# A change to a kernel

A Trainium2 kernel in raw Bass. Each change is traced through the code before it is run; then its result is given, and at the end why.

## The inputs

From the reference program:

~~~python
kernel_name = 'mk_adj_preln_d1_adj_512_b7adfb'
_drawn_inputs = setup_inputs
def setup_inputs(seed: int = 0):
    np.random.seed(seed)
    _w = jnp.asarray
    def _rec_inputs():
        import jax
        import jax.numpy as jnp
        _gk = jax.random.key(seed)
        x = -0.0002928 + 1 * jax.random.normal(jax.random.fold_in(_gk, 1), (2708, 512), jnp.float32)
        _a = jax.random.bernoulli(jax.random.fold_in(_gk, 2), 0.0118168, (2708, 2708))
        _a = jnp.logical_or(_a, jnp.swapaxes(_a, -1, -2))
        _a = jnp.logical_or(_a, jnp.eye(2708, dtype=bool))
        _af = _a.astype(jnp.float32)
        _af = _af * jax.random.uniform(jax.random.fold_in(_gk, 3), (2708, 2708), jnp.float32, 0.05, 1)
        adj = _af
        return x, adj
    x, adj = _rec_inputs()
    def _L0_gnn_setup():
        import jax, jax.numpy as jnp
        import numpy as np
        N, NFEAT, NHID = (8192, 512, 1024)
        def _gc(x, adj, W, b):
            return adj @ (x @ W) + b
        key = jax.random.key(seed)
        ks = jax.random.split(key, 8)
        def glorot(k, shape):
            bound = 1.0 / np.sqrt(shape[0])
            return jax.random.uniform(k, shape, jnp.float32, -bound, bound)
        return {'x': jax.random.normal(ks[0], (N, NFEAT), jnp.float32), 'adj': jax.random.uniform(ks[1], (N, N), jnp.float32), 'W1': glorot(ks[2], (NFEAT, NHID)), 'b1': glorot(ks[3], (NHID,)), 'W2': glorot(ks[4], (NHID, NHID)), 'b2': glorot(ks[5], (NHID,)), 'W3': glorot(ks[6], (NHID, NFEAT)), 'b3': glorot(ks[7], (NFEAT,))}
    _L0_gnn_all = _L0_gnn_setup()
    _L0_gnn_in = {k: v for k, v in _L0_gnn_all.items() if k in ('W1', 'b1', 'W2', 'b2', 'W3', 'b3', )}
    del _L0_gnn_all
    return {
        "x": x,
        "adj": adj,
        "L0_gnn_W1": _L0_gnn_in["W1"],
        "L0_gnn_b1": _L0_gnn_in["b1"],
        "L0_gnn_W2": _L0_gnn_in["W2"],
        "L0_gnn_b2": _L0_gnn_in["b2"],
        "L0_gnn_W3": _L0_gnn_in["W3"],
        "L0_gnn_b3": _L0_gnn_in["b3"],
    }
def setup_inputs(seed=0):
    import zlib
    import numpy as np
    out = dict(_drawn_inputs(seed))
    spreads = {}
    factors = {'L0_gnn_b1': 29.652, 'L0_gnn_b2': 200.0, 'L0_gnn_b3': 200.0}
    for name, (base, spread) in spreads.items():
        noise = np.random.default_rng([zlib.crc32(name.encode()), seed]).standard_normal(out[name].shape)
        drawn = base * np.exp(spread * noise) if base else spread * noise
        out[name] = jnp.asarray(drawn.astype(out[name].dtype))
    for name, factor in factors.items():
        out[name] = (out[name] * factor).astype(out[name].dtype)
    return out
~~~

## The kernel

This version passes the check below. Parts that the changes do not touch are left out, as marked.

~~~python
from contextlib import ExitStack
import concourse.bass as bass
from concourse import mybir
F32 = mybir.dt.float32
F32R = mybir.dt.float32r
ALU = mybir.AluOpType
ACT = mybir.ActivationFunctionType
P = 128
BANK = 512
EPS = 1e-5
STEP = 32
PAIRS = 10
FULL = 21
SHORT = 21
ORDER = (1, 2, 3, 4, 5, 6, 0, 7, 8, 9)
EARLY = 8
BLOCKS = [b for t in ORDER for b in (t, t + PAIRS)] + [20, SHORT]
WIDTH = (512, 512, 330)
# ... lines 19 to 25 stand in the diff
W2_PLACE = {X11: 0, X12: 1, S3: 2, S1: 3, X22: 4, S2: 5, S4: 6}
RING = 5
# ... lines 28 to 33 stand in the diff
INNER = 5
class Tile:
# ... lines 36 to 41 stand in the diff
    def __init__(self, phase, chunk, part, banks):
        self.phase, self.chunk, self.part, self.banks = phase, chunk, part, banks
        self.tiles, self.tail, self.left = [], None, None
        self.inner = None
        self.block = None
        self.done = []
        self.before = []
        self.free_drained = self.free_copied = None
class Plan:
    def __init__(self):
        self.steps, self.groups = [], []
        self.cuts = self.raws = self.slots = self.tails = 0
        self.raw_user = [None] * RAW
        self.done = self.drained = self.copied = self.stat = self.relu = self.comb = self.final = 0
        self.used = 0
        self.slot_user = [None] * RING
# ... lines 58 to 64 left out
            self.pending.pop(0)[1]()
    def later(self, cuts, emit):
# ... lines 67 to 73 stand in the diff
        before = self.raw_user[j.raw % RAW]
# ... lines 75 to 80 stand in the diff
            user = self.slot_user[j.slot % RING]
            j.place_freed = user.freed if user else None
            self.slot_user[j.slot % RING] = j
        self.steps.append(("cut", j))
        return j
# ... lines 86 to 95 left out
        assert buf not in self.owed
# ... lines 97 to 126 left out
class Pass1Tile:
    def __init__(self, kind, cut):
        self.kind, self.cut, self.ready = kind, cut, cut + 1
        self.raw = self.raw_freed = self.pair_freed = self.slot = None
        self.freed = self.place_freed = None
        self.chunk = self.block = self.n = self.k = self.col = self.a = None
# ... lines 133 to 140 stand in the diff
        tiles.append(j)
        return j
    def take_raw(j):
        nonlocal raws
        j.raw = raws
        raws += 1
        before = raw_user[j.raw % RAW1]
# ... lines 148 to 153 left out
        j.raw_count = raw_counts[j.raw % RAW1]
    xs = []
    def take_x(block):
        q = tile("x")
        q.block, q.q = block, len(xs)
        xs.append(q)
        steps.append(("cut", q))
        return q
# ... lines 162 to 183 stand in the diff
                k.chunk, k.block, k.n, k.a, k.raw, k.slot = c, b, n, 1, j.raw, j.slot
                k.raw_count = j.raw_count
                k.partner = j
# ... lines 187 to 207 left out
def plan_main():
    p = Plan()
    p.done = 8 * CHUNKS
    p.drained = p.copied = 4 * CHUNKS
# ... lines 212 to 219 left out
    def h1_phase(lag):
        def emit(g, j):
            def go():
# ... lines 223 to 237 left out
                else:
                    p.stationary("h1", b - PAIRS, X12, turn, side)
                    p.comb += 4
                    p.steps.append(("combine", ("h1", b - PAIRS, turn, p.stat, p.comb - 4)))
            return go
# ... lines 243 to 249 stand in the diff
            p.emit_due()
            p.later(lag if b != SHORT else LAG, emit(g, j))
# ... lines 252 to 260 left out
        for part in range(7):
# ... lines 262 to 311 left out
        part, c = g.part, g.chunk
        p.count_drains(g, range(4), 2 if part == 4 else 1)
        bufs = busy = None
        if part in (1, 4):
# ... lines 316 to 365 left out
    def drain_w2(g, ms):
        part = g.part
# ... lines 368 to 370 left out
                  6: [("e", m) for m in ms]}.get(part)
        needs = {0: [("e", m) for m in ms], 1: [("e", 4 + m) for m in ms], 3: [("e", 4 + m) for m in ms],
# ... lines 373 to 379 stand in the diff
            p.owed |= set(finals)
            def relu():
# ... lines 382 to 391 left out
    def w3_phase(lag):
# ... lines 393 to 455 left out
        w2_end = p.cuts
        for j, b in enumerate(BLOCKS):
# ... lines 458 to 464 stand in the diff
                p.emit_due()
            due = max(p.cuts + (lag if b != SHORT else LAG), w2_end + 11 + j)
# ... lines 467 to 497 left out
    def drain3(g):
        part = g.part
# ... lines 500 to 504 left out
        for where, half, side, last in {1: [(4, 0, 0, 1)], None: [(6, 1, 1, 4), (2, 0, 1, 5)],
                                        4: [(0, 1, 0, 6)]}.get(part, []):
# ... lines 507 to 509 left out
        if finals:
            number = g.free_drained
# ... lines 512 to 524 left out
def gcn_kernel(nc, x, xT, adjT, W1, W2, W3, b1, b2T, b3T, outT, TS, P1, P2, HS, W2S, T2, H2):
    N, F = x.shape
    H = W1.shape[1]
    TAIL = N % P
# ... lines 529 to 535 stand in the diff
    groups = plan.groups
    base = nc.sbuf_base + (-nc.sbuf_base) % 64
    def place(name, shape, dtype, offset):
        size = 4
        for n in shape[1:]:
            size *= n
        assert base + offset + size <= nc.sbuf_usable_end, (name, base + offset + size - nc.sbuf_usable_end)
        return nc.alloc_sbuf_tensor_at(name, shape, dtype, offset=base + offset)
# ... lines 544 to 546 left out
    after_still = FULL * 2 * F * 4
    rep = place("rep", [P, F], F32, after_still)
    b1_rows = place("b1_rows", [P, H], F32, after_still)
    W1c = place("W1c", [P, KF, 2, H], F32R, after_still + 4 * H)
    raw1_at = after_still + 4 * H + KF * 2 * H * 4
    raw1 = place("raw1", [P, RAW1, 2, BANK], F32, raw1_at)
# ... lines 553 to 561 left out
    rep2 = place("rep2", [P, H], F32, left_at + 12 * H)
# ... lines 563 to 567 left out
    S = place("S", [P, PAIRS, 7, 2, QUARTER], F32R, 0)
# ... lines 569 to 573 left out
    raw = place("raw", [P, RAW, BANK], F32, raw_at)
    ring_at = raw_at + RAW * BANK * 4
    ring = place("ring", [P, RING, 2, BANK], F32R, ring_at)
    made = place("made", [P, 2, 4, BANK], F32, ring_at)
# ... lines 578 to 583 stand in the diff
    parts = place("parts", [P, 8, BANK], F32, z)
    prep = place("prep", [P, 4, F], F32, z + 8 * BANK * 4)
    pair3 = place("pair3", [P, 3, F], F32, z)
# ... lines 587 to 589 left out
    rep3 = place("rep3", [P, F], F32, tail_at + BANK * 4)
# ... lines 591 to 599 left out
    def e(i, c=0):
        return parts[:, i, 0:WIDTH[c]]
# ... lines 602 to 610 stand in the diff
    def stage_uses(s, chunks):
        return len([i for i in range(8 * chunks) if i % STAGES == s])
    with ExitStack() as ctx:
        def sem(name):
            return ctx.enter_context(nc.semaphore(name))
# ... lines 616 to 631 stand in the diff
        shift_done = sem("shift_done")
# ... lines 633 to 637 left out
        lo1_done = sem("lo1_done")
# ... lines 639 to 642 left out
        raw_in = [sem(f"raw_in{r}") for r in range(RAW)]
# ... lines 644 to 649 left out
        group_done = sem("group_done")
        drained = sem("drained")
# ... lines 652 to 661 left out
        e_stored = [sem(f"e_stored{i}") for i in range(8)]
# ... lines 663 to 665 left out
        prep_in = [sem(f"prep_in{i}") for i in range(4)]
        prep_done = sem("prep_done")
        prep_out = [sem(f"prep_out{i}") for i in range(4)]
        finished = sem("finished")
        block = ctx.enter_context(nc.Block())
        def stored_sem(buf):
            return {"e": e_stored, "g": g_stored, "u": u_stored, "v": v_stored}[buf[0]][buf[1]]
# ... lines 673 to 675 left out
        def x_tile(q):
            return (rep[0:REP, :], slice(0, REP)) if q.block == SHORT else (xin[:, q.block, 1, :], slice(0, P))
        def x_column(n, which):
            rows = slice(0, REP if xs1[n].block == SHORT else P)
# ... lines 680 to 686 stand in the diff
            src = raw[:, j.raw % RAW, :]
# ... lines 688 to 693 left out
            if j.kind == "w3w":
# ... lines 695 to 701 stand in the diff
        def stationary(a):
            phase, pair, part = a[0:3]
            if phase == "h1":
# ... lines 705 to 721 left out
        pass3_groups = [g for g in groups if g.phase == "pass3"]
        kept = [16 * len([t for t in range(PAIRS) if t % PAIR_BUFS == i]) for i in range(PAIR_BUFS)]
        @block.sync
        def _(sp):
# ... lines 726 to 732 stand in the diff
                sp.dma_start(xin[:, b, 1, :], x[b * P:(b + 1) * P, :]).then_inc(x_in[b], 16)
            def store_made(i):
# ... lines 735 to 737 left out
                sp.dma_start(TS[t, :, :, within(c)], made[:, i % 2, :, 0:WIDTH[c]]).then_inc(made_stored[i % 2], 16)
# ... lines 739 to 790 left out
            def load(j):
# ... lines 792 to 794 left out
                if j.kind == "h1":
                    need = columns_chunk(j.block) + 1
                    if need > seen["p1"]:
                        for s in range(STAGES):
# ... lines 799 to 807 stand in the diff
                        for buf, value in at["h2", need].items():
# ... lines 809 to 817 stand in the diff
                    sp.dma_start(raw[:, r, 0:WIDTH[j.chunk]], adjT[b * P:(b + 1) * P, columns(a, j.chunk)]) \
                        .then_inc(raw_in[r], 16)
# ... lines 820 to 846 left out
                elif j.kind == "w3w":
                    sp.dma_start(raw[:, r, :], W3[j.k * P:(j.k + 1) * P, :]).then_inc(raw_in[r], 16)
                elif j.kind == "p2" and j.part in DIRECT:
                    k, a = DIRECT[j.part]
                    if ("p2", j.chunk) not in seen:
                        seen["p2", j.chunk] = 1
                        for buf, value in at["p2", j.chunk].items():
                            sp.wait_ge(stored_sem(buf), value)
# ... lines 855 to 862 stand in the diff
                if kind == "cut":
                    load(a)
                elif kind == "tail":
                    n, c, half, _ = a.tail
                    if n > 1:
                        sp.wait_ge(tail_lo, n - 1)
                    else:
                        sp.wait_ge(lo1_done, tails1[-1].cut + 1)
# ... lines 871 to 876 stand in the diff
        def _(act):
            act.wait_ge(rep_zeroed, 1)
            act.activation(spread[0:1, 0:1], rep[0:1, 0:1], ACT.Sqrt).then_inc(table_loaded, 1)
            def root(n):
                act.wait_ge(shift_done, 2 * (n + 1))
                act.activation(x_column(n, "root"), x_column(n, "v"), ACT.Sqrt).then_inc(root_done, 1)
            def centre(n):
                tile, rows = x_tile(xs1[n])
                act.activation(tile, tile, ACT.Relu, bias=x_column(n, "-mean")).then_inc(centred, 1)
            def cut1(j):
                w = WIDTH[j.chunk] if j.chunk is not None else None
                if j.kind == "x":
# ... lines 889 to 892 left out
                    hi = still_tail1[rows, :] if j.block == SHORT else still[:, j.block, 0, :]
# ... lines 894 to 902 stand in the diff
                    if j.chunk > 0:
# ... lines 904 to 909 stand in the diff
                else:
                    if j.a == 0:
                        act.wait_ge(first_half_in, 16)
                    else:
                        act.wait_ge(raw1_in[j.raw % RAW1], j.raw_count)
                    if j.place_freed:
# ... lines 916 to 927 stand in the diff
                elif j.slot == 0:
                    for i in range(2):
                        act.wait_ge(made_stored[i], 16 * made_total // 2)
                elif j.slot == RING - 1:
                    act.wait_ge(group_done, 8 * CHUNKS)
# ... lines 933 to 945 left out
            for kind, j in steps1:
# ... lines 947 to 953 left out
                for m in range(KF):
                    for a in range(2):
                        i = 8 * c + 2 * m + a
                        s = i % STAGES
                        if a == 0:
                            if i >= STAGES:
                                act.wait_ge(stage_stored[s], 16 * (i // STAGES))
                            act.wait_ge(group_done, i + 1)
                            act.copy(stage(s)[:, 0:WIDTH[c]], ps[:, 2 * m, 0:WIDTH[c]]).then_inc(copied, 1)
# ... lines 963 to 969 stand in the diff
                    if a not in first_cuts:
                        cut(a)
                elif kind == "tail":
                    n, c = a.tail[0:2]
                    act.wait_ge(tail_in, 48 * n)
                    act.wait_ge(group_done, a.tail[3])
# ... lines 976 to 979 left out
                elif kind == "block" and a[0].phase == "h1":
                    g, turn, side, number, n = a
# ... lines 982 to 997 left out
                elif kind == "stat":
                    phase, pair, part = a[0:3]
# ... lines 1000 to 1002 left out
                    else:
                        if pair >= EARLY and part == X11 or pair == 20:
                            act.wait_ge(group_done, w3_groups[-1].done[-1])
                        if part in (S1, S2, S3, S4) and pair < PAIRS:
                            act.wait_ge(combined, plan.comb_of["w3", pair, part])
                        else:
                            b = pair + PAIRS if part in (X12, X22) and pair < PAIRS else pair
# ... lines 1010 to 1030 stand in the diff
                    c = g.chunk
                    if g.phase == "pass2":
                        for m in range(KF):
                            act.wait_ge(group_done, g.done[m])
                            act.copy(U[:, m, within(c)], ps[:, g.banks[m], 0:WIDTH[c]]).then_inc(copied, 1)
# ... lines 1036 to 1044 left out
                elif kind == "relu":
                    g, ms, finals, number, n = a
# ... lines 1047 to 1052 left out
                elif kind == "store" and a[0].phase == "pass2":
                    g, bufs, number = a
# ... lines 1055 to 1058 left out
                    for m, buf in enumerate(bufs):
                        src = {"e": e(buf[1], c), "u": U[:, m, within(c)], "v": V[:, m, within(c)]}[buf[0]]
                        act.dma_start(P2[side * KF + m, :, columns(half, c)], src).then_inc(stored_sem(buf), 16)
                elif kind == "store" and a[0].phase == "w2":
                    g, ms, finals, n = a
                    half = 0 if g.part in (1, 5) else 1
                    act.wait_ge(relu_done, n)
# ... lines 1066 to 1072 stand in the diff
                    side = 0 if g.part in (1, 6) else 1
                    if g.part == 1:
                        act.wait_ge(finished, plan.final_of[g.chunk, 1])
                    else:
# ... lines 1077 to 1082 stand in the diff
        def _(dve):
            dve.memset(rep[:, :], 0.0).then_inc(rep_zeroed, 1)
            dve.memset(raw_tail[:, :, :], 0.0).then_inc(zeroed, 1)
            def statistics(n):
                tile, rows = x_tile(xs1[n])
                if xs1[n].block == SHORT:
                    dve.wait_ge(rep_in, 48)
                else:
                    dve.wait_ge(x_in[xs1[n].block], 16)
                half = 6 * (n % 2)
                dve.bn_stats(stats[rows, half:half + 6], tile).then_inc(stats_done, 1)
                dve.wait_ge(stats_done, n + 1)
                dve.bn_aggr(moments[rows, 2 * n:2 * n + 2], stats[rows, half:half + 6]).then_inc(moments_done, 1)
                if n == 0:
                    dve.wait_ge(table_loaded, 1)
                dve.wait_ge(moments_done, n + 1)
                dve.tensor_scalar(x_column(n, "v"), moments[rows, 2 * n + 1:2 * n + 2], EPS, None, ALU.add) \
                    .then_inc(shift_done, 1)
                dve.tensor_scalar(x_column(n, "-mean"), moments[rows, 2 * n:2 * n + 1], -1.0, None, ALU.mult) \
                    .then_inc(shift_done, 1)
            def inverse(n):
                v, r, vrr, step, scale = (x_column(n, k) for k in ("v", "r", "vrr", "step", "scale"))
                dve.wait_ge(root_done, n + 1)
                dve.reciprocal(r, x_column(n, "root")).then_inc(inverse_done, 1)
                dve.wait_ge(inverse_done, n + 1)
                dve.tensor_scalar(vrr, v, r, r, ALU.mult, ALU.mult).then_inc(newton_done, 1)
                dve.wait_ge(newton_done, 3 * n + 1)
                dve.tensor_scalar(step, vrr, -0.5, 1.5, ALU.mult, ALU.add).then_inc(newton_done, 1)
                dve.wait_ge(newton_done, 3 * n + 2)
                dve.tensor_tensor(scale, step, r, ALU.mult).then_inc(newton_done, 1)
            def cut1(j):
                w = WIDTH[j.chunk] if j.chunk is not None else None
                if j.a == 0:
                    statistics(0)
# ... lines 1117 to 1125 stand in the diff
                            inverse(n + 1)
                dve.wait_ge(hi1_done, j.cut + 1)
                if j.kind == "x":
# ... lines 1129 to 1136 left out
                    else:
                        dve.scalar_tensor_tensor(still[:, j.block, 1, :], xin[:, j.block, 1, :],
                                                 x_column(n, "scale"),
                                                 still[:, j.block, 0, :].bitcast(F32), ALU.mult, ALU.subtract) \
                            .then_inc(lo1_done, 1)
                elif j.kind == "tail":
                    rows = slice(2 * STEP, REP)
                    dve.tensor_tensor(slot_tail1[rows, :, 0:w], raw_tail[rows, :, 0:w],
                                      slot_tail1[rows, :, 0:w].bitcast(F32), ALU.subtract).then_inc(lo1_done, 1)
                elif j.kind == "weight":
                    cols = slice(j.col * F, (j.col + 1) * F)
# ... lines 1148 to 1160 stand in the diff
                dve.tensor_tensor(lo, src, hi.bitcast(F32), ALU.subtract).then_inc(lo_done, 1)
            for kind, j in steps1:
# ... lines 1163 to 1176 left out
            for kind, a in steps:
# ... lines 1178 to 1187 left out
                elif kind == "block" and a[0].phase == "h1":
                    g, turn, side, number, n = a
# ... lines 1190 to 1196 left out
                    for half in range(2):
                        cols = slice(half * F, (half + 1) * F)
                        dve.wait_ge(group_done, g.done[half])
                        dve.tensor_tensor(pair_buf[:, i, side, cols], ps[:, g.banks[half], :], b1_rows[:, cols],
                                          ALU.add).then_inc(drained, 1)
                elif kind == "stat":
                    dve.wait_ge(stat_hi, a[-1])
                    hi, lo, src = stationary(a)
                    dve.tensor_tensor(lo, src, hi.bitcast(F32), ALU.subtract).then_inc(stat_lo, 1)
# ... lines 1206 to 1224 stand in the diff
                        dve.wait_ge(short_hi, 1)
                        dve.scalar_tensor_tensor(still_tail2[rows, :], rep2[rows, :], 0.0,
# ... lines 1227 to 1232 left out
                elif kind == "drain" and a[0].part != 0 and a[0].phase == "pass2":
                    g, bufs, busy, number = a
# ... lines 1235 to 1322 left out
        def _(pool):
            def make(i):
# ... lines 1325 to 1327 left out
                Y11, Y12 = (raw1[:, a.raw % RAW1, k, 0:w] for k in range(2))
                Y21, Y22 = (raw1[:, b.raw % RAW1, k, 0:w] for k in range(2))
# ... lines 1330 to 1335 stand in the diff
                pool.tensor_tensor(T1_, Y12, Y11, ALU.subtract).then_inc(made_done, 1)
                pool.wait_ge(raw1_in[b.raw % RAW1], b.raw_count)
                pool.tensor_tensor(T3_, Y22, Y12, ALU.subtract).then_inc(made_done, 1)
                pool.wait_ge(made_done, 4 * i + 1)
                pool.tensor_tensor(T2_, Y22, T1_, ALU.subtract).then_inc(made_done, 1)
                pool.wait_ge(made_done, 4 * i + 3)
                pool.tensor_tensor(T4_, Y21, T2_, ALU.subtract).then_inc(made_done, 1)
# ... lines 1343 to 1375 left out
            def prep_load(i, src, dst):
                if state["out"][i]:
                    pool.wait_ge(prep_out[i], state["out"][i])
                pool.dma_start(dst, src).then_inc(prep_in[i], 16)
                state["in"][i] += 16
            def prep_store(i, dst, src):
                pool.dma_start(dst, src).then_inc(prep_out[i], 16)
                state["out"][i] += 16
            def prep_w2(q):
# ... lines 1385 to 1399 left out
                pool.wait_ge(prep_in[2], state["in"][2])
                pool.wait_ge(prep_done, n + 3)
                pool.tensor_tensor(x12, x12, x11, ALU.subtract).then_inc(prep_done, 1)
                prep_store(0, W2S[H1_PLACE[S2], q, :, :], x11)
                pool.wait_ge(prep_done, n + 4)
                prep_store(2, W2S[H1_PLACE[S4], q, :, :], x12)
# ... lines 1406 to 1431 stand in the diff
            for i in range(PAIR_BUFS):
                pool.wait_ge(sums_stored[i], 2 * kept[i])
            for q in range(KF):
                prep_w2(q)
            for c in range(CHUNKS):
                for buf, value in at["p2", c].items():
                    pool.wait_ge(stored_sem(buf), value)
# ... lines 1439 to 1450 left out
            for kind, a in steps:
# ... lines 1452 to 1465 left out
                for m in range(2):
                    i = (turn - 2 + m) % 4
                    pool.wait_ge(prep_in[i], got[i])
                    tile = e(where + m, c)
                    pool.tensor_tensor(tile, tile, prep[:, i, 0:WIDTH[c]], ALU.add).then_inc(finished, 1)
        @block.tensor
        def _(pe):
            def three(out, st_hi, st_lo, mv_hi, mv_lo, start, stop=False):
# ... lines 1474 to 1483 stand in the diff
                        pe.wait_ge(lo1_done, tails1[c].ready)
                    order = [(m, a) for m in range(KF) for a in range(2)]
                    if j.a == 0:
                        order = [(m, a) for a in range(2) for m in range(KF)]
                    for m, a in order:
                        cols = slice(m * P, (m + 1) * P)
                        bank = 2 * m + a
                        if j.a == 0 and (m, a) == (0, 1):
                            pe.wait_ge(lo1_done, j.partner.ready)
                        if j.n == 0 and c > 0:
                            if a == 0:
                                pe.wait_ge(copied, 4 * (c - 1) + m + 1)
# ... lines 1496 to 1502 stand in the diff
                    if not last:
                        mm.then_inc(slot1_used, 1)
            def bank_free(g, i):
                before = g.before[i]
# ... lines 1507 to 1515 left out
            def block_group(g):
# ... lines 1517 to 1520 left out
                halves = range(2) if g.phase == "h1" else (0,)
# ... lines 1522 to 1627 left out
def kernel(**inputs):
# ... lines 1629 to 1632 left out
    x, adj = get["x"], get["adj"]
    W1, W2, W3 = (get[f"L0_gnn_W{n}"] for n in (1, 2, 3))
# ... lines 1635 to 1654 stand in the diff
~~~

## The check

Each version is built for the chip and then run in the instruction-level simulator with its race detector on. The run must end, and the outputs must be finite and agree with the reference within bounds. A version can fail by a data race, a semaphore race, a deadlock, NaN or inf, wrong values, a read of memory that it has not written, or a refusal by the build. The simulator fills memory that was never written with NaN and refuses most reads of bytes that still belong to an earlier tile. The race detector takes semaphore waits and drains, with what follows from them, as order. Queue order serves between TensorE's matmuls and transposes, except in the row-tile case below; on another engine it does not order a compute instruction's write after an earlier compute instruction's read, whatever the distance. It also counts as data races, when nothing orders them, two engines on one PSUM bank and 32-partition quadrant, reads included; two matmuls from different row tiles of one tiling mode into one bank and quadrant; and two Pool instructions in which different Q7 cores both read or both write the same 16 partitions, the cores being counted from each operand's start partition. A wait on an engine's compute instruction covers its earlier compute instructions. Most reads of SBUF or PSUM bytes last written under another tensor's name are refused, padding included.

## Change 1, to the kernel above

~~~diff
--- before.py
+++ after.py
@@ -19,7 +19,7 @@
 START = (0, 512, 1024)
 CHUNKS = 3
 HALF = sum(WIDTH)
-NP = 2 * HALF
+STRIDE = 1360
 DIRECT = {0: (0, 0), 1: (1, 0), 6: (1, 1)}
 X11, X12, S2, S3, S1, X22, S4 = range(7)
 H1_PLACE = {S2: 0, S3: 1, S4: 2, S1: 3, X22: 4}
@@ -28,6 +28,7 @@
 RAW = 5
 RAW1 = 5
 RING1 = 2
+RING0 = 4
 STAGES = 6
 PAIR_BUFS = 3
 LAG = 5
@@ -36,6 +37,7 @@
     def __init__(self, kind, cut):
         self.kind, self.cut = kind, cut
         self.raw = self.raw_freed = self.slot = None
+        self.loads = self.raw_count = None
         self.block = self.part = self.pair = self.chunk = self.half = self.k = None
         self.freed = self.place_freed = None
 class Group:
@@ -67,7 +69,7 @@
         at = self.cuts + cuts
         self.pending.append((at, emit))
         self.pending.sort(key=lambda q: q[0])
-    def tile(self, kind, ring):
+    def tile(self, kind, ring, loads=1):
         j = Tile(kind, self.cuts)
         self.cuts += 1
         j.raw = self.raws
@@ -75,6 +77,8 @@
         j.raw_freed = before.cut + 1 if before else None
         self.raw_user[j.raw % RAW] = j
         self.raws += 1
+        j.loads = loads
+        j.raw_count = (before.raw_count if before else 0) + 16 * loads
         if ring:
             j.slot = self.slots
             self.slots += 1
@@ -133,8 +137,8 @@
         self.raw_count = None
         self.q = self.partner = None
 def plan_pass1():
-    tiles, steps, raws, slots, used = [], [], 0, 0, 0
-    raw_user, slot_user, raw_counts = [None] * RAW1, [None] * RING1, [0] * RAW1
+    tiles, steps, raws, used = [], [], 0, 0
+    raw_user, slot_user, raw_counts = [None] * RAW1, [None] * RING0, [0] * RAW1
     by_chunk, tails = [], []
     def tile(kind):
         j = Pass1Tile(kind, len(tiles))
@@ -162,22 +166,27 @@
     for c in range(CHUNKS):
         mine = []
         for n, b in enumerate(BLOCKS[:-1]):
+            second = take_x(b) if c == 0 and n == 1 else None
             j = tile("adj")
             j.chunk, j.block, j.n = c, b, n
             first = c == 0 and n == 0
+            if second:
+                j.partner = second
+                steps.append(("cut", j))
             take_raw(j)
-            j.slot = slots
-            slots += 1
-            user = slot_user[j.slot % RING1]
+            j.slot = n % (RING1 if c else RING0)
+            user = slot_user[j.slot]
             j.place_freed = user.freed if user else None
-            slot_user[j.slot % RING1] = j
+            slot_user[j.slot] = j
             used += b != 20
             j.freed = ("group", 8 * (c + 1)) if b == 20 else ("slot", used)
             mine.append(j)
-            steps.append(("cut", j))
-            if c == 0:
+            if c == 0 and n != 1:
+                steps.append(("cut", j))
                 j.partner = take_x(b)
                 j.ready = j.partner.ready
+            elif c > 0:
+                steps.append(("cut", j))
             if first:
                 j.a = 0
                 k = tile("adj")
@@ -243,7 +252,7 @@
         for j, b in enumerate(BLOCKS):
             g = p.group("h1", None, None, [(2 * j) % 8, (2 * j + 1) % 8])
             g.block = b
-            t = p.tile("h1", True)
+            t = p.tile("h1", True, 3 if b == SHORT else 1)
             t.block = b
             g.tiles.append(t)
             p.release(t, g, True)
@@ -373,7 +382,7 @@
                  4: spare}.get(part)
         busy = [p.busy(b) for b in needs] if needs else [None, None]
         p.steps.append(("drain", (g, ms, busy, spare)))
-        if part == 2:
+        if part == 1:
             at["paced", g.chunk] = p.drained
         if finals:
             number = p.drained
@@ -458,7 +467,7 @@
             g = p.group("w3", None, None, [(j + 4) % 8])
             g.block = b
             for half in (0, 1):
-                t = p.tile("w3", True)
+                t = p.tile("w3", True, 3 if b == SHORT else 1)
                 t.block, t.half = b, half
                 g.tiles.append(t)
                 p.release(t, g, half == 1)
@@ -529,7 +538,7 @@
     KF, KH = F // P, H // P
     REP = 2 * STEP + TAIL
     QUARTER = F // 2
-    assert N // P == FULL and NP >= N and NP % 2 == 0 and H == 2 * F and F == BANK
+    assert N // P == FULL and N == 2 * HALF and STRIDE >= HALF and H == 2 * F and F == BANK
     tiles1, steps1, chunks1, tails1, xs1 = plan_pass1()
     plan, at = plan_main()
     steps = plan.steps
@@ -578,6 +587,7 @@
     slot_tail1 = place("slot_tail1", [P, 2, BANK], F32R, ring_at + 8 * BANK * 4)
     z = ring_at + RING * 2 * BANK * 4
     slots1 = place("slots1", [P, RING1, 2, 2, BANK], F32R, z)
+    slots0 = place("slots0", [P, RING0 - RING1, 2, 2, BANK], F32R, after_still + 4 * H)
     stage_b = place("stage_b", [P, 3, BANK], F32, z + RING1 * 4 * BANK * 4)
     still_tail1 = place("still_tail1", [P, F], F32R, z + RING1 * 4 * BANK * 4 + 3 * BANK * 4)
     pair_buf = place("pair_buf", [P, PAIR_BUFS, 2, H], F32, z)
@@ -602,9 +612,15 @@
     def spill(i, c):
         return (spill_0[:, 0:WIDTH[c]], spill_1[:, 0:WIDTH[c]], spill_23[:, 0, 0:WIDTH[c]],
                 spill_23[:, 1, 0:WIDTH[c]])[i]
+    def slot1(j, part, a, c):
+        if j.slot < RING1:
+            return slots1[:, j.slot, part, a, 0:WIDTH[c]]
+        return slots0[:, j.slot - RING1, part, a, 0:WIDTH[c]]
     def stage(s):
         return (stage_a, stage_b)[s // 3][:, s % 3, :]
     def columns(half, c):
+        return slice(half * STRIDE + START[c], half * STRIDE + START[c] + WIDTH[c])
+    def nodes(half, c):
         return slice(half * HALF + START[c], half * HALF + START[c] + WIDTH[c])
     def within(c):
         return slice(START[c], START[c] + WIDTH[c])
@@ -616,16 +632,13 @@
         ps = ctx.enter_context(nc.psum_tensor("ps", [P, 8, BANK], F32))
         zeroed = sem("zeroed")
         rep_zeroed = sem("rep_zeroed")
-        rep2_zeroed = sem("rep2_zeroed")
-        rep3_zeroed = sem("rep3_zeroed")
+        warmed = sem("warmed")
         cols_in = sem("cols_in")
         b1_in = sem("b1_in")
         raw1_in = [sem(f"raw1_in{r}") for r in range(RAW1)]
         tail1_in = sem("tail1_in")
         x_in = [sem(f"x_in{n}") for n in range(FULL)]
         rep_in = sem("rep_in")
-        rep2_in = sem("rep2_in")
-        rep3_in = sem("rep3_in")
         table_loaded = sem("table_loaded")
         stats_done = sem("stats_done")
         moments_done = sem("moments_done")
@@ -680,7 +693,7 @@
             k = ("-mean", "v", "root", "r", "vrr", "step", "scale").index(which)
             return spread[rows, 7 * n + k:7 * n + k + 1]
         def block_width(b):
-            return min(P, NP - b * P)
+            return min(P, N - b * P)
         def h1_stat(part):
             return (even, odd)[part % 2]
         def cut_tile(j):
@@ -695,7 +708,7 @@
                 return W3c[:, j.k, 0, :], W3c[:, j.k, 1, :], src
             hi, lo = ring[:, j.slot % RING, 0, :], ring[:, j.slot % RING, 1, :]
             if j.kind in ("h1", "w3"):
-                w = block_width(j.block)
+                w = REP if j.block == SHORT else P
                 return [a.rearrange("p (k i) -> p k i", k=KF)[:, :, 0:w] for a in (hi, lo, src)]
             w = WIDTH[j.chunk]
             return hi[:, 0:w], lo[:, 0:w], src[:, 0:w]
@@ -726,7 +739,7 @@
             def load_x(q):
                 b = q.block
                 if b == SHORT:
-                    sp.wait_ge(rep_zeroed, 1)
+                    sp.wait_ge(warmed, 3)
                     for r in range(3):
                         sp.dma_start(rep[r * STEP:r * STEP + TAIL, :], x[b * P:N, :]).then_inc(rep_in, 16)
                     return
@@ -799,9 +812,10 @@
                             sp.wait_ge(stage_stored[s], 16 * stage_uses(s, need))
                         seen["p1"] = need
                     w = block_width(j.block)
-                    sp.dma_start(raw[:, r, :].rearrange("p (k i) -> p k i", k=KF)[:, :, 0:w],
-                                 P1[:, :, j.block * P:j.block * P + w].rearrange("k p i -> p k i")) \
-                        .then_inc(raw_in[r], 16)
+                    for i in range(j.loads):
+                        sp.dma_start(raw[:, r, :].rearrange("p (k i) -> p k i", k=KF)[:, :, i * STEP:i * STEP + w],
+                                     P1[:, :, j.block * P:j.block * P + w].rearrange("k p i -> p k i")) \
+                            .then_inc(raw_in[r], 16)
                 elif j.kind == "w3":
                     need = columns_chunk(j.block)
                     if need > seen["h2"]:
@@ -809,9 +823,10 @@
                             sp.wait_ge(stored_sem(buf), value)
                         seen["h2"] = need
                     w = block_width(j.block)
-                    sp.dma_start(raw[:, r, :].rearrange("p (k i) -> p k i", k=KF)[:, :, 0:w],
-                                 H2[j.half * KF:(j.half + 1) * KF, :, j.block * P:j.block * P + w]
-                                 .rearrange("k p i -> p k i")).then_inc(raw_in[r], 16)
+                    for i in range(j.loads):
+                        sp.dma_start(raw[:, r, :].rearrange("p (k i) -> p k i", k=KF)[:, :, i * STEP:i * STEP + w],
+                                     H2[j.half * KF:(j.half + 1) * KF, :, j.block * P:j.block * P + w]
+                                     .rearrange("k p i -> p k i")).then_inc(raw_in[r], 16)
                 elif j.kind == "moving" and j.part in DIRECT:
                     k, a = DIRECT[j.part]
                     b = j.pair + k * PAIRS
@@ -855,8 +870,8 @@
                     sp.dma_start(raw[:, r, 0:WIDTH[j.chunk]], P2[k * KF + j.pair, :, columns(a, j.chunk)]) \
                         .then_inc(raw_in[r], 16)
                 elif j.kind == "p2":
-                    i = {S2: 2, S3: 1, S1: 0, X22: 3}[j.part]
-                    sp.wait_ge(prep_out[i], 16 * (KF + j.chunk * KF + j.pair + 1))
+                    i = {S2: 3, S3: 1, S1: 0, X22: 2}[j.part]
+                    sp.wait_ge(prep_out[i // 2 * 2], 16 * (KF + j.chunk * KF + j.pair + 1))
                     sp.dma_start(raw[:, r, 0:WIDTH[j.chunk]], T2[i, j.pair, :, within(j.chunk)]) \
                         .then_inc(raw_in[r], 16)
             for kind, a in steps:
@@ -871,6 +886,9 @@
                     for r in range(3):
                         sp.dma_start(raw_tail[r * STEP:r * STEP + TAIL, 0, 0:WIDTH[c]],
                                      adjT[SHORT * P:N, columns(half, c)]).then_inc(tail_in, 16)
+            g = pass3_groups[-1]
+            sp.wait_ge(drained, g.free_drained - 1)
+            sp.dma_start(outT[0:P, columns(1, g.chunk)], e(0, g.chunk)).then_inc(e_stored[0], 16)
             for i in range(8):
                 sp.wait_ge(e_stored[i], plan.stored["e", i])
         @block.scalar
@@ -894,9 +912,9 @@
                     act.activation(hi, tile, ACT.Relu, scale=x_column(n, "scale")).then_inc(hi1_done, 1)
                     if n == 0:
                         root(1)
-                    elif n + 2 <= SHORT:
+                    elif n > 1 and n + 2 <= SHORT:
                         root(n + 2)
-                    if n + 1 <= SHORT:
+                    if n != 1 and n + 1 <= SHORT:
                         centre(n + 1)
                 elif j.kind == "tail":
                     act.wait_ge(tail1_in, 48 * (j.chunk + 1))
@@ -904,6 +922,7 @@
                         act.wait_ge(group_done, 8 * j.chunk)
                     act.copy(slot_tail1[0:REP, :, 0:w], raw_tail[0:REP, :, 0:w]).then_inc(hi1_done, 1)
                 elif j.kind == "weight":
+                    act.wait_ge(group_done, 8)
                     act.wait_ge(raw1_in[j.raw % RAW1], j.raw_count)
                     act.copy(W1c[:, j.k, 0, j.col * F:(j.col + 1) * F], raw1[:, j.raw % RAW1, 0, :]) \
                         .then_inc(hi1_done, 1)
@@ -916,12 +935,14 @@
                         what, n = j.place_freed
                         act.wait_ge(slot1_used if what == "slot" else group_done, n)
                     a = slice(0, 2) if j.a is None else slice(j.a, j.a + 1)
-                    act.copy(slots1[:, j.slot % RING1, 0, a, 0:w], raw1[:, j.raw % RAW1, a, 0:w]) \
+                    act.copy(slot1(j, 0, a, j.chunk), raw1[:, j.raw % RAW1, a, 0:w]) \
                         .then_inc(hi1_done, 1)
-                    if j.a == 1:
+                    if j.chunk == 0 and j.n == 1:
                         root(2)
+                        centre(2)
+                        root(3)
             def cut(j):
-                act.wait_ge(raw_in[j.raw % RAW], 16 * (j.raw // RAW + 1))
+                act.wait_ge(raw_in[j.raw % RAW], j.raw_count)
                 if j.place_freed:
                     what, n = j.place_freed
                     act.wait_ge(slot_used if what == "slot" else group_done, n)
@@ -963,7 +984,7 @@
                             act.wait_ge(copied, 4 * c + m + 1)
                         else:
                             act.wait_ge(drained, 4 * c + m + 1)
-                        act.dma_start(P1[m, :, columns(a, c)], stage(s)[:, 0:WIDTH[c]]) \
+                        act.dma_start(P1[m, :, nodes(a, c)], stage(s)[:, 0:WIDTH[c]]) \
                             .then_inc(stage_stored[s], 16)
             for kind, a in steps:
                 if kind == "cut":
@@ -1010,21 +1031,12 @@
                             act.wait_ge(copied, plan.ready_of["w3", b])
                     hi, lo, src = stationary(a)
                     act.copy(hi, src).then_inc(stat_hi, 1)
-                elif kind == "short":
-                    g, number = a
-                    wide, told = (rep2, rep2_in) if g.phase == "h1" else (rep3, rep3_in)
-                    act.wait_ge(drained, number)
-                    for r in (1, 2):
-                        act.dma_start(wide[r * STEP:r * STEP + TAIL, :], wide[0:TAIL, :]).then_inc(told, 16)
                 elif kind == "short_stat":
                     g = a[0]
+                    act.wait_ge(drained, g.free_drained)
                     if g.phase == "h1":
-                        act.wait_ge(rep2_zeroed, 1)
-                        act.wait_ge(rep2_in, 32)
                         act.activation(still_tail2[0:REP, :], rep2[0:REP, :], ACT.Relu).then_inc(short_hi, 1)
                     else:
-                        act.wait_ge(rep3_zeroed, 1)
-                        act.wait_ge(rep3_in, 32)
                         act.activation(still_tail3[0:REP, :], rep3[0:REP, :], ACT.Copy).then_inc(short_hi, 1)
                 elif kind == "drain" and a[0].part == 0:
                     g = a[0]
@@ -1066,7 +1078,7 @@
                     for m, (which, i) in zip(ms, finals):
                         k = m if g.part in (1, 6) else KF + m
                         tile = e(i, g.chunk) if which == "e" else spill(i, g.chunk)
-                        act.dma_start(H2[k, :, columns(half, g.chunk)], tile).then_inc(stored_sem((which, i)), 16)
+                        act.dma_start(H2[k, :, nodes(half, g.chunk)], tile).then_inc(stored_sem((which, i)), 16)
                 elif kind == "store":
                     g, finals, number = a
                     half = 0 if g.part in (1, 5) else 1
@@ -1077,6 +1089,8 @@
                         act.wait_ge(drained, number)
                     for m in range(2):
                         k = 2 * side + m
+                        if g is pass3_groups[-1] and m == 0:
+                            continue
                         act.dma_start(outT[k * P:(k + 1) * P, columns(half, g.chunk)], e(finals[1] + m, g.chunk)) \
                             .then_inc(e_stored[finals[1] + m], 16)
         @block.vector
@@ -1117,9 +1131,10 @@
                     inverse(0)
                 elif j.a == 1:
                     statistics(1)
-                elif j.kind == "x" and j.q > 0 or j.kind == "adj" and j.partner:
+                    inverse(1)
+                elif j.kind == "x" and j.q > 1 or j.kind == "adj" and j.partner:
                     n = j.q if j.kind == "x" else j.partner.q
-                    if j.kind == "adj" or j.block == SHORT:
+                    if n > 1 and (j.kind == "adj" or j.block == SHORT):
                         if n + 2 <= SHORT:
                             statistics(n + 2)
                         if n + 1 <= SHORT:
@@ -1148,13 +1163,13 @@
                     dve.tensor_tensor(W1c[:, j.k, 1, cols], raw1[:, j.raw % RAW1, 0, :],
                                       W1c[:, j.k, 0, cols].bitcast(F32), ALU.subtract).then_inc(lo1_done, 1)
                 else:
-                    s = j.slot % RING1
                     a = slice(0, 2) if j.a is None else slice(j.a, j.a + 1)
-                    dve.tensor_tensor(slots1[:, s, 1, a, 0:w], raw1[:, j.raw % RAW1, a, 0:w],
-                                      slots1[:, s, 0, a, 0:w].bitcast(F32), ALU.subtract).then_inc(lo1_done, 1)
-                    if j.a == 1:
-                        inverse(1)
+                    dve.tensor_tensor(slot1(j, 1, a, j.chunk), raw1[:, j.raw % RAW1, a, 0:w],
+                                      slot1(j, 0, a, j.chunk).bitcast(F32), ALU.subtract).then_inc(lo1_done, 1)
+                    if j.chunk == 0 and j.n == 1:
                         statistics(2)
+                        inverse(2)
+                        statistics(3)
             def cut(j):
                 dve.wait_ge(hi_done, j.cut + 1)
                 hi, lo, src = cut_tile(j)
@@ -1206,19 +1221,15 @@
                 elif kind == "short" and a[0].phase == "h1":
                     g = a[0]
                     dve.wait_ge(made_done, 4 * made_total)
-                    dve.memset(rep2[:, :], 0.0).then_inc(rep2_zeroed, 1)
-                    dve.wait_ge(rep2_zeroed, 1)
                     for half in range(2):
                         cols = slice(half * F, (half + 1) * F)
                         dve.wait_ge(group_done, g.done[half])
-                        dve.tensor_tensor(rep2[0:TAIL, cols], ps[0:TAIL, g.banks[half], :], b1_rows[0:TAIL, cols],
+                        dve.tensor_tensor(rep2[0:REP, cols], ps[0:REP, g.banks[half], :], b1_rows[0:REP, cols],
                                           ALU.add).then_inc(drained, 1)
                 elif kind == "short":
                     g = a[0]
-                    dve.memset(rep3[:, :], 0.0).then_inc(rep3_zeroed, 1)
-                    dve.wait_ge(rep3_zeroed, 1)
                     dve.wait_ge(group_done, g.done[0])
-                    dve.tensor_copy(rep3[0:TAIL, :], ps[0:TAIL, g.banks[0], :]).then_inc(drained, 1)
+                    dve.tensor_copy(rep3[0:REP, :], ps[0:REP, g.banks[0], :]).then_inc(drained, 1)
                 elif kind == "short_stat":
                     rows = slice(STEP, STEP + TAIL)
                     if a[0].phase == "h1":
@@ -1330,6 +1341,8 @@
                 T2_, T3_, T1_, T4_ = (made[:, i % 2, k, 0:w] for k in range(4))
                 if i >= 2:
                     pool.wait_ge(made_stored[i % 2], 16 * (i // 2))
+                else:
+                    pool.wait_ge(lo1_done, xs1[i].ready)
                 if a.a == 0:
                     pool.wait_ge(first_half_in, 16)
                 pool.wait_ge(raw1_in[a.raw % RAW1], a.raw_count)
@@ -1406,26 +1419,24 @@
             def prep_moving(c, q):
                 w = WIDTH[c]
                 y11, y12, y21, y22 = (prep[:, i, 0:w] for i in range(4))
-                for i, (k, a) in enumerate(((q, 0), (q, 1), (KF + q, 0), (KF + q, 1))):
-                    prep_load(i, P2[k, :, columns(a, c)], prep[:, i, 0:w])
+                for i in range(2):
+                    pool.wait_ge(prep_out[2 * i + 1], state["out"][2 * i + 1])
+                    prep_load(2 * i, P2[i * KF + q, :, :].rearrange("p (a n) -> p a n", a=2)[:, :, within(c)],
+                              prep[:, 2 * i:2 * i + 2, 0:w])
                 n = state["done"]
                 state["done"] += 4
                 pool.wait_ge(prep_in[0], state["in"][0])
-                pool.wait_ge(prep_in[1], state["in"][1])
                 pool.tensor_tensor(y11, y12, y11, ALU.subtract).then_inc(prep_done, 1)
-                pool.wait_ge(prep_in[3], state["in"][3])
+                pool.wait_ge(prep_in[2], state["in"][2])
                 pool.wait_ge(prep_done, n + 1)
                 pool.tensor_tensor(y12, y22, y12, ALU.subtract).then_inc(prep_done, 1)
+                pool.tensor_tensor(y22, y22, y11, ALU.subtract).then_inc(prep_done, 1)
                 pool.wait_ge(prep_done, n + 2)
-                prep_store(0, T2[0, q, :, within(c)], y11)
-                prep_store(1, T2[1, q, :, within(c)], y12)
-                pool.tensor_tensor(y22, y22, y11, ALU.subtract).then_inc(prep_done, 1)
-                pool.wait_ge(prep_in[2], state["in"][2])
+                prep_store(0, T2[0:2, q, :, within(c)].rearrange("s p n -> p s n"), prep[:, 0:2, 0:w])
                 pool.wait_ge(prep_done, n + 3)
                 pool.tensor_tensor(y21, y21, y22, ALU.subtract).then_inc(prep_done, 1)
-                prep_store(2, T2[2, q, :, within(c)], y22)
                 pool.wait_ge(prep_done, n + 4)
-                prep_store(3, T2[3, q, :, within(c)], y21)
+                prep_store(2, T2[2:4, q, :, within(c)].rearrange("s p n -> p s n"), prep[:, 2:4, 0:w])
             for kind, a in steps:
                 if kind == "combine" and a[0] == "h1":
                     combine1(*a[1:])
@@ -1474,10 +1485,12 @@
                 pe.matmul(out, st_hi, mv_hi, start=start, stop=False)
                 pe.matmul(out, st_hi, mv_lo, start=False, stop=False)
                 return pe.matmul(out, st_lo, mv_hi, start=False, stop=stop)
+            pe.wait_ge(rep_zeroed, 1)
+            for n in range(3):
+                pe.matmul(ps[:, 7, :], rep[:, 0:P], rep[:, :], start=True, stop=True).then_inc(warmed, 1)
             for c in range(CHUNKS):
                 w = WIDTH[c]
                 for j in chunks1[c]:
-                    s = j.slot % RING1
                     last = j.block == 20
                     pe.wait_ge(lo1_done, j.ready)
                     if last:
@@ -1496,7 +1509,7 @@
                             else:
                                 pe.wait_ge(drained, 4 * (c - 1) + m + 1)
                         mm = three(ps[:, bank, 0:w], still[:, j.block, 0, cols], still[:, j.block, 1, cols],
-                                   slots1[:, s, 0, a, 0:w], slots1[:, s, 1, a, 0:w], start=j.n == 0)
+                                   slot1(j, 0, a, c), slot1(j, 1, a, c), start=j.n == 0)
                         if last:
                             pe.matmul(ps[:, bank, 0:w], still_tail1[0:REP, cols], slot_tail1[0:REP, a, 0:w],
                                       start=False, stop=True).then_inc(group_done, 1)
@@ -1635,20 +1648,22 @@
     b1, b2, b3 = (get[f"L0_gnn_b{n}"] for n in (1, 2, 3))
     N, F = x.shape
     H = W1.shape[1]
-    wide = ((0, 0), (0, NP - N))
+    def halves(a):
+        return np.pad(a.reshape(len(a), 2, HALF), ((0, 0), (0, 0), (0, STRIDE - HALF))).reshape(len(a), 2 * STRIDE)
     arrays = {
-        "x": x, "xT": np.pad(x.T, wide), "adjT": np.pad(adj.T, wide), "W1": W1, "W2": W2, "W3": W3, "b1": b1,
+        "x": x, "xT": halves(x.T), "adjT": halves(adj.T), "W1": W1, "W2": W2, "W3": W3, "b1": b1,
         "b2T": b2.reshape(-1, P).T, "b3T": b3.reshape(-1, P).T,
     }
     arrays = {k: np.ascontiguousarray(v) for k, v in arrays.items()}
     nc = bacc.Bacc("TRN2", target_bir_lowering=False, num_devices=1)
     args = [nc.dram_tensor(k, v.shape, F32, kind="ExternalInput").ap() for k, v in arrays.items()]
-    outT = nc.dram_tensor("outT", (F, NP), F32, kind="ExternalOutput").ap()
+    outT = nc.dram_tensor("outT", (F, 2 * STRIDE), F32, kind="ExternalOutput").ap()
     scratch = {
-        "TS": (PAIRS, P, 4, HALF), "P1": (F // P, P, NP), "P2": (H // P, P, NP), "HS": (PAIRS, 5, P, F),
-        "W2S": (4, 4, P, F), "T2": (4, 4, P, HALF), "H2": (H // P, P, NP),
+        "TS": (PAIRS, P, 4, STRIDE), "P1": (F // P, P, N), "P2": (H // P, P, 2 * STRIDE), "HS": (PAIRS, 5, P, F),
+        "W2S": (4, 4, P, F), "T2": (4, 4, P, STRIDE), "H2": (H // P, P, N),
     }
     more = [nc.dram_tensor(k, shape, F32, kind="Internal").ap() for k, shape in scratch.items()]
     gcn_kernel(nc, *args, outT, *more)
     result = run_bass_kernel_spmd(nc, [arrays], core_ids=[0])
-    return np.ascontiguousarray(result.results[0]["outT"][:, :N].T)
+    out = result.results[0]["outT"].reshape(F, 2, STRIDE)[:, :, :HALF].reshape(F, N)
+    return np.ascontiguousarray(out.T)
~~~

### Trace

1. The diff, hunk by hunk:
   - `NP` goes; `STRIDE = 1360` and `RING0 = 4` arrive.
   - `Tile` gets `loads` and `raw_count`; SHORT h1/w3 tiles load three times.
   - The pass-1 plan gives chunk 0 four slots and moves the second x tile ahead of its adj tile.
   - `at["paced", ...]` is taken at part 1.
   - `slots0` is placed at `after_still + 4 * H`, with `slot1()` choosing the buffer.
   - `columns` uses STRIDE; `nodes` uses HALF.
   - `rep2`/`rep3` memsets, replica DMAs and four semaphores go; `warmed` is added.
   - T2 indices and `prep_out` indices are remapped.
   - SP takes one final `outT` store.
   - The order of `root`, `centre`, `statistics`, `inverse` changes for the first x tiles; weights wait `group_done` 8.
   - The short drains cover 84 rows.
   - `make` gains a `lo1_done` wait.
   - `prep_moving` uses paired DMAs and moves the y22 subtraction ahead of the n+2 wait.
   - TensorE runs three warming matmuls into bank 7.
   - Host arrays are padded per half.

2. Layout. HALF = 512+512+330 = 1354 and N = 2708 = 2*1354. `columns(1, 2)` is 1360+1024 = 2384 to 2714, inside 2720. P1 and H2 are read by contiguous block, so `nodes(1, 2)` = 2378 to 2708 fits their width N. The host pads xT and adjT by half and strips outT likewise. The shapes agree.

3. Do the four slots overlap live data? `slots0` takes 2*2*2*512*4 = 16384 bytes from `after_still + 4096`, exactly where W1c (32768 bytes) starts. Chunk 0 uses n % 4; slots 2 and 3 are in `slots0`. `rep` and `b1_rows` end by +4096. The weight copy now has `act.wait_ge(group_done, 8)`, so all chunk-0 matmuls have read the slots before W1c is written; DVE's W1c write follows `hi1_done`. Where the weight steps stand in `steps1` is in left-out lines. For reuse, chunk 1 n=0 takes slot 0, whose user is chunk 0 n=20, freed by group 8; n=1 takes slot 1, last used by n=17. Both waits are carried in `place_freed`.

4. Do the moved statistics form a cycle? At j.a == 1 DVE runs statistics(1) and inverse(1). ACT ran `root(1)` after x 0, so root_done 2 arrives. For adj n=1, ACT copies hi, then `root(2)` waits shift_done 6. DVE writes lo and runs statistics(2), which supplies 6; inverse(2) waits root_done 3, already on its way; statistics(3) supplies shift_done 8 for `root(3)`. For q=2 the regular rule gives statistics(4), inverse(3), `root(4)` and `centre(3)`. Nothing is duplicated or missing. `centre(2)` is behind shift_done 6, after bn_stats has read the tile.

5. Warming matmuls: `rep` is all zero behind `rep_zeroed`, and SP loads replicas only after `warmed` 3. Bank 7 is later written by TensorE with start on n == 0, which queue order covers. Data and written bits are safe there.

6. Tripled short block: TAIL = 20 and REP = 84. Three loads at columns 0, 32 and 64 give 48 increments, and `raw_count` adds 16*3 for that tile and carries on in the same raw slot. Gap columns 20:32 and 52:64 hold older `raw` data under the same name. They become finite stationary rows 20:32 and 52:64; `raw_tail` was zeroed and its DMAs write only rows 0:20, 32:52 and 64:84, so these products are zero. `b1_rows` serves full 128-row blocks. ACT's `short_stat` now waits on `g.free_drained`. The row count that `block_group` writes, and where that count is set, are left out.

7. `prep_moving` contents: P2 viewed as two halves puts (q,0), (q,1) in prep 0, 1 and (KF+q,0), (KF+q,1) in prep 2, 3, the same four tiles as before. T2[2] now receives y21 and T2[3] y22; SP maps X22 to 2 and S2 to 3. The semaphores read are `prep_out[0]` and `prep_out[2]`, each rising by 16 per q. Before loading, waits on `prep_out[2*i+1]` cover the odd buffers' stores from `prep_w2`, and `prep_load` covers the even ones and the paired stores. These agree.

8. `prep_moving` order, with c=0, q=0 and done base n:
   - op1: `y11 = y12 - y11`, giving n+1.
   - wait `prep_in[2]`, wait n+1.
   - op2: `pool.tensor_tensor(y12, y22, y12, ALU.subtract)`, giving n+2; it reads prep 3.
   - op3: `pool.tensor_tensor(y22, y22, y11, ALU.subtract)`, giving n+3; it writes prep 3.
   - only then `pool.wait_ge(prep_done, n + 2)`.

   Is op3's operand y11 ready? Yes, the wait on n+1 stands before op2. Is op2's read of y22 finished before op3 overwrites y22? Formerly the n+2 wait stood between the two. Now no instruction stands between them, and the only waits before op3 reach n+1, op1's completion. The check says queue order on Pool does not order a write after an earlier read. The accesses cover identical bytes, prep[:, 3, 0:512], on all 128 partitions. The DMA waits cannot help because both instructions come after them.

9. Could same-core processing close this? The Trainium skill's GPSIMD page says consecutive Pool instructions are not a barrier between cores, with each core working on its own partitions. That makes a numerical error unlikely, as each core meets its own rows in turn, but supplies no wait, and the stated detector takes only waits and drains here. Another in-place chain in the code keeps the discipline: `prep_w2` waits n+2 before overwriting x11. The pair repeats for q=1 to 3 and for chunks 1 and 2, up to q=3, c=2 with width 330, always without a wait.

10. Remaining stores: the first paired store follows n+2, which covers y11 and y12; op4 waits n+3 before reading y22, and the second store waits n+4. SP's last outT store waits on `free_drained - 1`, whose numbering is in left-out lines. Neither affects step 8.

11. Weighing: the layout, slot reuse, statistics order and T2 remap hold in the printed lines. The write of y22 directly behind op2's read of it is unordered on every schedule and is met at the first `prep_moving`. Values would probably be right, so the forecast is a reported data race on `prep`.

Verdict before the run: it fails with a data race (chance of passing: 7 in 100).

### Result

The version passed the check. It also gave the right result on a Trainium2 chip.

## Why change 1 passed

A near version failed with a data race:

~~~text
RaceCondition: Single-core race (core 0)
WRITE(rep_51) without proper synchronization with prior op READ(rep_51) which is PE instruction #3, but this WRITE is only synchronized with PE instructions through #0. The current op is SDMA packets on HWDGE queue of SP (qSPDynamicHW) engines 0,1,2,3,4,5,6,7,8,9 (#23 on engine 0).
Prior Instruction I-9281 :  PE Matmult out=[dt.float32@ps_set+3584:[[4096, 128], [1, 512]]] in=[dt.float32@rep_51_set:[[512, 128], [1, 512]], dt.float32@rep_51_set:[[512, 128], [1, 128]]] start_tensor_calc=True stop_tensor_calc=True tile_size=(128, 128) tile_position=(0, 0) 
[cut]
~~~

From that version to this one:

~~~diff
--- before.py
+++ after.py
@@ -633,4 +633,5 @@
         zeroed = sem("zeroed")
         rep_zeroed = sem("rep_zeroed")
+        warmed = sem("warmed")
         cols_in = sem("cols_in")
         b1_in = sem("b1_in")
@@ -739,5 +740,5 @@
                 b = q.block
                 if b == SHORT:
-                    sp.wait_ge(rep_zeroed, 1)
+                    sp.wait_ge(warmed, 3)
                     for r in range(3):
                         sp.dma_start(rep[r * STEP:r * STEP + TAIL, :], x[b * P:N, :]).then_inc(rep_in, 16)
@@ -1486,6 +1487,6 @@
                 return pe.matmul(out, st_lo, mv_hi, start=False, stop=stop)
             pe.wait_ge(rep_zeroed, 1)
-            for _ in range(3):
-                pe.matmul(ps[:, 7, :], rep[:, 0:P], rep[:, :], start=True, stop=True)
+            for n in range(3):
+                pe.matmul(ps[:, 7, :], rep[:, 0:P], rep[:, :], start=True, stop=True).then_inc(warmed, 1)
             for c in range(CHUNKS):
                 w = WIDTH[c]
~~~

The new warming matmuls are the easiest place to break. `pe.matmul(ps[:, 7, :], rep[:, 0:P], rep[:, :], ...)` reads all of `rep`, and `load_x` for the SHORT block later writes rows of `rep` by DMA from SP. In the near version SP waited only on `rep_zeroed`, which DVE's memset raises and which says nothing of TensorE's reads. The message names this pair: the SP DMA's WRITE of `rep_51` against the READ by PE instruction #3, whose output `ps_set+3584` is bank 7 (7 * 512). The write was synchronized with PE only through #0.

Here each of the three matmuls raises `warmed`, and `sp.wait_ge(warmed, 3)` stands before the replica loads. The deciding rule is the check's: a write from another queue needs a semaphore wait that covers the earlier read. The zero products stay harmless because the first real group in bank 7 has `start=j.n == 0` and follows in TensorE order.

The adjacent Pool subtractions in `prep_moving` also passed. Both use whole tiles from the same start partition. The Trainium skill's GPSIMD page says a core starts instruction N+1 once it finishes its share of N, so each core has read its rows of `y22` before overwriting them. Why the detector accepted the pair is not shown by any message.

The trace in hindsight. Step 8 went wrong. It took `pool.tensor_tensor(y22, y22, y11, ALU.subtract)` behind `pool.tensor_tensor(y12, y22, y12, ALU.subtract)` as an unordered write after a read. It applied the check's sentence on queue order to this in-place pair, assuming that the detector reports it; the simulator pass contradicts that for this pair.

Step 9 held the evidence on the chip question. All operands are `prep[:, i, 0:w]`, so each Q7 core reads and writes only its own rows, and the GPSIMD page's warning concerns partitions that a different core wrote. The page's wording also gives the per-core order, which answers the chip question.

Step 11 then called the pair "unordered on every schedule" and ranked it above step 5, which had already closed the actual risk with `warmed` 3. The passing version does contain the suspected pair, and it drew no report.

To carry over. When dummy matmuls are added that read a buffer later filled by DMA, check that the DMA waits on the matmuls' own completion, not only on the memset before them. For adjacent Pool instructions over the same partitions, check whether any core touches rows that another core handles; even where none does, a read of what the earlier one wrote, or a write over what it read, needs a wait or an explicit drain, the in-place pair here, which drew no report, apart.
